# A change to a kernel

A Trainium2 kernel in Tile for eight cores. Each change is traced through the code before it is run; then its result is given, and at the end why.

## The inputs

From the reference program:

~~~python
kernel_name = 'mk_conv_seq_d1_conv_nchw512_372756'
_drawn_inputs = setup_float32
def setup_float32(seed: int = 0):
    np.random.seed(seed)
    _w = jnp.asarray
    def _rec_inputs():
        import jax
        import jax.numpy as jnp
        _gk = jax.random.key(0)
        x = 7.22e-05 + 1 * jax.random.normal(jax.random.fold_in(_gk, 1), (16, 512, 32, 32), jnp.float32)
        return x
    x = _rec_inputs()
    def _L0_conv_setup():
        import jax, jax.numpy as jnp
        import numpy as np
        NUM_GROUPS = 32
        EPS = 1e-06
        NUM_HEADS = 8
        def group_norm32(x, gamma, beta):
            b, c, h, w = x.shape
            xf = x.astype(jnp.float32).reshape(b, NUM_GROUPS, -1)
            mean = xf.mean(axis=-1, keepdims=True)
            var = xf.var(axis=-1, keepdims=True)
            xn = ((xf - mean) * jax.lax.rsqrt(var + EPS)).reshape(b, c, h, w)
            xn = xn * gamma[None, :, None, None] + beta[None, :, None, None]
            return xn.astype(x.dtype)
        key = jax.random.key(0)
        ks = jax.random.split(key, 4)
        b, c, h, w = (16, 512, 32, 32)
        x = jax.random.normal(ks[0], (b, c, h, w), dtype=jnp.float32)
        w_qkv = jax.random.normal(ks[1], (3 * c, c), dtype=jnp.float32) * (1.0 / np.sqrt(c))
        b_qkv = jnp.zeros((3 * c,), dtype=jnp.float32)
        w_proj = jax.random.normal(ks[2], (c, c), dtype=jnp.float32) * (1.0 / np.sqrt(c))
        b_proj = jnp.zeros((c,), dtype=jnp.float32)
        gamma = jnp.ones((c,), dtype=jnp.float32)
        beta = jnp.zeros((c,), dtype=jnp.float32)
        return {'x': x, 'w_qkv': w_qkv, 'b_qkv': b_qkv, 'w_proj': w_proj, 'b_proj': b_proj, 'gamma': gamma, 'beta': beta}
    _L0_conv_all = _L0_conv_setup()
    _L0_conv_in = {k: v for k, v in _L0_conv_all.items() if k in ('w_qkv', 'b_qkv', 'w_proj', 'b_proj', 'gamma', 'beta', )}
    del _L0_conv_all
    return {
        "x": x,
        "L0_conv_w_qkv": _L0_conv_in["w_qkv"],
        "L0_conv_b_qkv": _L0_conv_in["b_qkv"],
        "L0_conv_w_proj": _L0_conv_in["w_proj"],
        "L0_conv_b_proj": _L0_conv_in["b_proj"],
        "L0_conv_gamma": _L0_conv_in["gamma"],
        "L0_conv_beta": _L0_conv_in["beta"],
    }
def setup_float32(seed=0):
    import zlib
    import numpy as np
    out = dict(_drawn_inputs(seed))
    spreads = {'L0_conv_b_qkv': (0.0, 0.1),
     'L0_conv_b_proj': (0.0, 0.1),
     'L0_conv_gamma': (1.0, 0.2),
     'L0_conv_beta': (0.0, 0.1)}
    factors = {}
    for name, (base, spread) in spreads.items():
        noise = np.random.default_rng([zlib.crc32(name.encode()), seed]).standard_normal(out[name].shape)
        drawn = base * np.exp(spread * noise) if base else spread * noise
        out[name] = jnp.asarray(drawn.astype(out[name].dtype))
    for name, factor in factors.items():
        out[name] = (out[name] * factor).astype(out[name].dtype)
    return out
def setup_inputs():
    return {k: jnp.asarray(v).astype(jnp.bfloat16) for k, v in setup_float32(0).items()}
~~~

## The kernel

This version passes the check below.

~~~python
import concourse.bass as bass
import concourse.tile as tile
from concourse import mybir
from concourse.masks import make_identity
from concourse.libnrt import PhysicalAddress
from concourse.kernels.custom_comms.operand import get_peer_info
BF = mybir.dt.bfloat16
F32 = mybir.dt.float32
ACT = mybir.ActivationFunctionType
OP = mybir.AluOpType
ET = mybir.EngineType
L2P = {PhysicalAddress.from_phys(p).to_logical(): PhysicalAddress.from_phys(p) for p in range(128)}
NB = 2
NT = 4
HW = 1024
SCALE = 0.125
EPS = 1e-6
SLICES = {0: [(0, 512), (512, 512)], 1: [(0, 512), (512, 256), (768, 256)]}
def input_shard_spec():
    return {"x": (("core_a", "core_b", "hbm"), None, None, None)}
class Step:
    __slots__ = ("b", "si", "n0", "ns", "pair", "ms", "unit")
class Unit:
    __slots__ = ("b", "si", "n0", "ns", "pair", "steps", "idx", "ptiles")
def build_units():
    units = []
    for b in range(NB):
        combos = []
        if b == 0:
            for pair in range(4):
                for si, (n0, ns) in enumerate(SLICES[b]):
                    combos.append((si, n0, ns, pair))
        else:
            for si, (n0, ns) in enumerate(SLICES[b]):
                for pair in range(4):
                    combos.append((si, n0, ns, pair))
        for si, n0, ns, pair in combos:
            u = Unit()
            u.b, u.si, u.n0, u.ns, u.pair, u.idx = b, si, n0, ns, pair, len(units)
            u.steps = []
            u.ptiles = {}
            units.append(u)
    steps = []
    for u in units:
        per = 512 // u.ns
        for m0 in range(0, 8, per):
            s = Step()
            s.b, s.si, s.n0, s.ns, s.pair, s.unit = u.b, u.si, u.n0, u.ns, u.pair, u
            s.ms = list(range(m0, m0 + per))
            u.steps.append(len(steps))
            steps.append(s)
    return units, steps
def kernel(tc, ins, outs):
    nc = tc.nc
    out = outs[0]
    x, wqkv, bqkv = ins["x"], ins["L0_conv_w_qkv"], ins["L0_conv_b_qkv"]
    wproj, bproj = ins["L0_conv_w_proj"], ins["L0_conv_b_proj"]
    gamma, beta = ins["L0_conv_gamma"], ins["L0_conv_beta"]
    units, steps = build_units()
    pieces = [(b, si, n0, ns) for b in range(NB) for si, (n0, ns) in enumerate(SLICES[b])]
    land = {}
    for b, si, n0, ns in pieces:
        land[b, si] = nc.dram_tensor(f"land_{b}_{si}", [8, 128, NT * ns], BF)
    from contextlib import ExitStack
    with ExitStack() as st:
        def pool(name, bufs=1, **kw):
            return st.enter_context(tc.tile_pool(name=name, bufs=bufs, **kw))
        const = pool("const")
        psS = pool("psS", 2, space=bass.MemoryType.PSUM)
        psA = pool("psA", 2, space=bass.MemoryType.PSUM)
        psM = pool("psM", 2, space=bass.MemoryType.PSUM)
        ppool = pool("ppool", 20)
        work = pool("work", 2)
        opool = pool("opool", 3)
        xs = [const.tile([128, NT, HW], BF, name=f"x{b}") for b in range(NB)]
        xn = [const.tile([128, NT, HW], BF, name=f"xn{b}") for b in range(NB)]
        wT = const.tile([128, NT, 1536], BF, name="wT")
        wpT = const.tile([128, NT, 512], BF, name="wpT")
        qk = [[const.tile([128, 2, HW], BF, name=f"qk{b}_{p}") for p in range(4)] for b in range(NB)]
        vv = [[const.tile([128, 8, 65], BF, name=f"v{b}_{m}") for m in range(8)] for b in range(NB)]
        ident = const.tile([128, 128], BF, name="ident")
        gmat = const.tile([128, 128], F32, name="gmat")
        par = const.tile([24, 128], BF, name="par")
        parT = const.tile([128, 24], F32, name="parT")
        bvb = const.tile([128, 512], BF, name="bvb")
        rzall = const.tile([128, 128], F32, name="rzall")
        def xsrc(b, t):
            return x[b, t * 128:(t + 1) * 128].rearrange("p h w -> p (h w)")
        for t in range(NT):
            eng = nc.sync if t % 2 == 0 else nc.scalar
            eng.dma_start(out=xs[0][:, t], in_=xsrc(0, t))
        nc.scalar.dma_start(out=par[0:4], in_=gamma.rearrange("(t p) -> t p", p=128))
        nc.scalar.dma_start(out=par[4:8], in_=beta.rearrange("(t p) -> t p", p=128))
        nc.scalar.dma_start(out=par[8:12], in_=bproj.rearrange("(t p) -> t p", p=128))
        nc.scalar.dma_start(out=par[12:24], in_=bqkv.rearrange("(t p) -> t p", p=128))
        for k in range(NT):
            for o0, on in ((0, 512), (512, 512)):
                nc.sync.dma_start(out=wT[:, k, o0:o0 + on], in_=wqkv[o0:o0 + on, k * 128:(k + 1) * 128], transpose=True)
        for k in range(NT):
            nc.sync.dma_start(out=wT[:, k, 1024:1536], in_=wqkv[1024:1536, k * 128:(k + 1) * 128], transpose=True)
        for k in range(NT):
            nc.sync.dma_start(out=wpT[:, k, :], in_=wproj[:, k * 128:(k + 1) * 128], transpose=True)
        nc.scalar.dma_start(out=bvb[:], in_=bqkv[1024:1536].rearrange("(a n) -> a n", a=1).to_broadcast([128, 512]))
        for t in range(NT):
            nc.scalar.dma_start(out=xs[1][:, t], in_=xsrc(1, t))
        make_identity(nc, ident[:])
        nc.gpsimd.memset(gmat[:], 1.0 / 16)
        nc.gpsimd.affine_select(out=gmat[:].rearrange("p (g j) -> p g j", j=16), in_=gmat[:].rearrange("p (g j) -> p g j", j=16),
                                pattern=[[-16, 8], [0, 16]], compare_op=OP.is_ge, fill=0.0, base=0, channel_multiplier=1)
        nc.gpsimd.affine_select(out=gmat[:].rearrange("p (g j) -> p g j", j=16), in_=gmat[:].rearrange("p (g j) -> p g j", j=16),
                                pattern=[[16, 8], [0, 16]], compare_op=OP.is_ge, fill=0.0, base=15, channel_multiplier=-1)
        for b in range(NB):
            for m in range(8):
                nc.gpsimd.memset(vv[b][m][:, :, 64:65], 1.0)
        def mm_tile(shape, dtype, name):
            return psM.tile(shape, dtype, name=name, tag="mm")
        ptp = mm_tile([128, 24], BF, "ptp")
        nc.tensor.transpose(ptp[:], par[:], ident[0:24, 0:24])
        nc.vector.tensor_copy(parT[:], ptp[:])
        gT, bT, bpT, bqT = parT[:, 0:4], parT[:, 4:8], parT[:, 8:12], parT[:, 12:24]
        ab = [None, None]
        def stats(b):
            st2 = work.tile([128, NT, 2], F32, name="st2")
            for t in range(NT):
                if b == 0 and t == 3:
                    junk = work.tile([128, HW], BF, name="junk")
                    sums = work.tile([128, 2], F32, name="sums")
                    nc.scalar.activation(junk[:], xs[b][:, t], ACT.Identity, accum_out=sums[:, 0:1])
                    nc.scalar.activation(junk[:], xs[b][:, t], ACT.Square, accum_out=sums[:, 1:2])
                    nc.vector.tensor_scalar(st2[:, t], sums[:], 1.0 / HW, None, op0=OP.mult)
                else:
                    bs = work.tile([128, 2, 6], F32, name="bs")
                    for h in range(2):
                        nc.vector.bn_stats(bs[:, h], xs[b][:, t, h * 512:(h + 1) * 512])
                    mv = work.tile([128, 2], F32, name="mv")
                    nc.vector.bn_aggr(mv[:], bs[:].rearrange("p a f -> p (a f)"))
                    nc.vector.tensor_copy(st2[:, t, 0:1], mv[:, 0:1])
                    nc.vector.scalar_tensor_tensor(st2[:, t, 1:2], mv[:, 0:1], mv[:, 0:1], mv[:, 1:2], op0=OP.mult, op1=OP.add)
            gp = mm_tile([128, NT, 2], F32, "gp")
            nc.tensor.matmul(gp[:].rearrange("p t k -> p (t k)"), gmat[:], st2[:].rearrange("p t k -> p (t k)"), start=True, stop=True)
            gs = work.tile([128, NT, 2], F32, name="gs")
            nc.vector.tensor_copy(gs[:], gp[:])
            var = work.tile([128, NT], F32, name="var")
            nc.vector.tensor_tensor(var[:], gs[:, :, 0], gs[:, :, 0], op=OP.mult)
            nc.vector.tensor_tensor(var[:], gs[:, :, 1], var[:], op=OP.subtract)
            nc.vector.tensor_scalar(var[:], var[:], 0.0, EPS, op0=OP.max, op1=OP.add)
            lnv = work.tile([128, NT], F32, name="lnv")
            nc.scalar.activation(lnv[:], var[:], ACT.Ln)
            nc.scalar.activation(lnv[:], lnv[:], ACT.Exp, scale=-0.5)
            a = work.tile([128, NT], F32, name="a")
            bb = work.tile([128, NT], F32, name="bb")
            nc.vector.tensor_tensor(a[:], lnv[:], gT, op=OP.mult)
            nc.vector.tensor_tensor(bb[:], gs[:, :, 0], a[:], op=OP.mult)
            nc.vector.tensor_tensor(bb[:], bT, bb[:], op=OP.subtract)
            for t in range(NT):
                if b == 0 and t == 2:
                    nc.scalar.activation(xn[b][:, t], xs[b][:, t], ACT.Identity, bias=bb[:, t:t + 1], scale=a[:, t:t + 1])
                elif b == 0 and t < 3:
                    nc.vector.tensor_scalar(xn[b][:, t], xs[b][:, t], a[:, t:t + 1], bb[:, t:t + 1], op0=OP.mult, op1=OP.add)
                else:
                    nc.gpsimd.tensor_scalar(xn[b][:, t], xs[b][:, t], a[:, t:t + 1], bb[:, t:t + 1], op0=OP.mult, op1=OP.add)
        stats(0)
        def f_qk(b, pair, which, half):
            def go():
                ps = mm_tile([128, 512], F32, "qkps")
                ot = which * 4 + pair
                for k in range(NT):
                    nc.tensor.matmul(ps[:], wT[:, k, ot * 128:(ot + 1) * 128], xn[b][:, k, half * 512:(half + 1) * 512],
                                     start=(k == 0), stop=(k == NT - 1))
                nc.vector.tensor_scalar(qk[b][pair][:, which, half * 512:(half + 1) * 512], ps[:], bqT[:, ot:ot + 1], None, op0=OP.add)
            return go
        def f_v(b, m):
            def go():
                ps = mm_tile([128, 512], F32, "vps")
                for k in range(NT):
                    nc.tensor.matmul(ps[:], xn[b][:, k, m * 128:(m + 1) * 128], wT[:, k, 1024:1536],
                                     start=(k == 0), stop=(k == NT - 1))
                nc.vector.tensor_tensor(vv[b][m][:, :, 0:64], ps[:].rearrange("p (h d) -> p h d", d=64),
                                        bvb[:].rearrange("p (h d) -> p h d", d=64), op=OP.add)
            return go
        o_tiles = {}
        oT_tiles = {}
        avs = {}
        zoff = [0]
        def f_av(u, e, j):
            nt = u.ns // 128
            def go():
                if j == 0:
                    avs[u.idx, e] = psA.tile([128, nt, 65], F32, name="av", tag="av")
                av = avs[u.idx, e]
                for m in range(8):
                    pt, off = u.ptiles[m]
                    nc.tensor.matmul(av[:, j], pt[:, e, off + j * 128: off + (j + 1) * 128], vv[u.b][m][:, u.pair * 2 + e, :],
                                     start=(m == 0), stop=(m == 7))
                if j == nt - 1:
                    z0 = zoff[0]
                    zoff[0] += nt
                    rz = rzall[:, z0:z0 + nt]
                    nc.vector.reciprocal(rz, av[:, :, 64])
                    if e == 0:
                        o_tiles[u.idx] = opool.tile([128, nt, 128], BF, name="o", tag="o")
                    nc.vector.tensor_tensor(o_tiles[u.idx][:, :, e * 64:(e + 1) * 64], av[:, :, 0:64],
                                            rz.rearrange("p (n a) -> p n a", a=1).to_broadcast([128, nt, 64]), op=OP.mult)
            return go
        def f_tr(u):
            nt = u.ns // 128
            def go():
                key = (u.b, u.si)
                if key not in oT_tiles:
                    oT_tiles[key] = opool.tile([128, 4, u.ns], BF, name=f"oT{u.ns}", tag="oT")
                tp = mm_tile([128, u.ns], BF, "trps")
                for j in range(nt):
                    nc.tensor.transpose(tp[:, j * 128:(j + 1) * 128], o_tiles[u.idx][:, j], ident[:])
                nc.vector.tensor_copy(oT_tiles[key][:, u.pair], tp[:])
            return go
        y_tiles = {}
        def f_proj(b, si, n0, ns, ct):
            def go():
                key = (b, si)
                if ct == 0:
                    y_tiles[key] = opool.tile([128, NT, ns], BF, name=f"y{ns}", tag="y")
                ps = mm_tile([128, ns], F32, "pjps")
                for k in range(NT):
                    nc.tensor.matmul(ps[:], wpT[:, k, ct * 128:(ct + 1) * 128], oT_tiles[key][:, k], start=(k == 0), stop=(k == NT - 1))
                nc.vector.scalar_tensor_tensor(y_tiles[key][:, ct], ps[:], bpT[:, ct:ct + 1], xs[b][:, ct, n0:n0 + ns], op0=OP.add, op1=OP.add)
                if ct == NT - 1:
                    send(b, si, n0, ns)
            return go
        piece_no = {(b, si): i for i, (b, si, _, _) in enumerate(pieces)}
        cc = st.enter_context(tc.collective(replica_groups=[list(range(8))], shared_outs=[l[:] for l in land.values()], sems=len(pieces)))
        first = [True]
        def send(b, si, n0, ns):
            recv = cc.sems[piece_no[b, si]]
            y = y_tiles[b, si]
            ld = land[b, si]
            for arm in tc.SwitchCoreId(engines=[ET.Pool, ET.SP], n=128):
                r = arm.logical % 8
                base = arm.logical - r
                if r != 0:
                    pi = get_peer_info(arm.pa, L2P[base])
                    cc.remote_dma(ld[r], y[:].rearrange("p t n -> p (t n)"), remote_sem=recv, pid=pi.peer_pid,
                                  routing_id=pi.peer_routing_id, dma_engine_mask=pi.peer_dma_mask)
                else:
                    if first[0]:
                        cc.wait_entry_barrier(synchronizes=[])
                    tot = sum(bin(get_peer_info(L2P[base + q], arm.pa).peer_dma_mask).count("1") for q in range(1, 8))
                    nc.sync.dma_start(out=out[b].rearrange("(t p) h w -> p t (h w)", p=128)[:, :, n0:n0 + ns], in_=y[:])
                    cc.wait_inc(recv, tot, acquire=[ld[:]])
                    for q in range(1, 8):
                        nc.sync.dma_start(out=out[q * 2 + b].rearrange("(t p) h w -> p t (h w)", p=128)[:, :, n0:n0 + ns],
                                          in_=ld[q].rearrange("p (t n) -> p t n", t=NT))
            first[0] = False
        MM = 0.263
        fill = []
        nsteps = len(steps)
        first_unit = {}
        for u in units:
            first_unit.setdefault((u.b, u.pair), u.steps[0])
        bstart = {0: 0, 1: min(u.steps[0] for u in units if u.b == 1)}
        order = 0
        def add(rel, dl, cost, fn):
            fill.append([rel, dl, len(fill), cost, fn])
        for b in range(NB):
            for pair in range(4):
                if b == 0 and pair == 0:
                    continue
                dl = first_unit[b, pair] - 2
                for half in range(2):
                    for which in (1, 0):
                        add(0 if b == 0 else 30, dl - (3 - (half * 2 + 1 - which)), 4 * MM, f_qk(b, pair, which, half))
            for m in range(8):
                add(0 if b == 0 else 30, bstart[b] + 8 - (7 - m), 4 * MM, f_v(b, m))
        lastu = {}
        for u in units:
            lastu[u.b, u.si] = u
            end = u.steps[-1] + 1
            nt = u.ns // 128
            n = len(u.steps)
            for e in range(2):
                for j in range(nt):
                    i = e * nt + j
                    add(end, end + (i * n) // (2 * nt), 8 * 65 / 512 * MM, f_av(u, e, j))
            add(end + n + 1, end + n + 2, nt * 0.066, f_tr(u))
        for (b, si), u in lastu.items():
            end = u.steps[-1] + 1
            n = len(u.steps)
            for ct in range(4):
                add(end + n + 3, end + n + 6 + 4 * ct, 4 * MM * u.ns / 512, f_proj(b, si, u.n0, u.ns, ct))
        S = {}
        def emit_qk(s):
            stp = steps[s]
            t = psS.tile([128, 2, 512], F32, name="s", tag="s")
            S[s] = t
            for i, m in enumerate(stp.ms):
                for e in range(2):
                    q = qk[stp.b][stp.pair]
                    nc.tensor.matmul(t[:, e, i * stp.ns:(i + 1) * stp.ns], q[64 * e:64 * e + 64, 1, m * 128:(m + 1) * 128],
                                     q[64 * e:64 * e + 64, 0, stp.n0:stp.n0 + stp.ns], start=True, stop=True)
        def emit_exp(s):
            stp = steps[s]
            p = ppool.tile([128, 2, 512], BF, name="p", tag="p")
            nc.scalar.activation(p[:], S[s][:], ACT.Exp, scale=SCALE)
            for i, m in enumerate(stp.ms):
                stp.unit.ptiles[m] = (p, i * stp.ns)
        total = sum(f[3] for f in fill)
        pace = total / nsteps * 1.02
        with tc.manual_schedule(engines={ET.PE}):
            for half in range(2):
                for which in (1, 0):
                    f_qk(0, 0, which, half)()
            emit_qk(0)
            acc = 0.0
            for s in range(nsteps):
                if s + 1 < nsteps:
                    emit_qk(s + 1)
                emit_exp(s)
                if s == 12:
                    stats(1)
                while True:
                    avail = [f for f in fill if f[0] <= s]
                    if not avail:
                        break
                    f = min(avail, key=lambda f: (f[1], f[2]))
                    if f[1] > s and acc >= pace * (s + 1):
                        break
                    fill.remove(f)
                    f[4]()
                    acc += f[3]
            for f in sorted(fill, key=lambda f: (f[1], f[2])):
                f[4]()
~~~

## The check

Each version is built for the chip and then run in the instruction-level simulator with its race detector on. The run must end, and the outputs must be finite and agree with the reference within bounds. A version can fail by a data race, a semaphore race, a deadlock, NaN or inf, wrong values, a read of memory that it has not written, or a refusal by the build. The simulator fills memory that was never written with NaN and refuses most reads of bytes that still belong to an earlier tile. Tile gives a tile its slot at its first write; tiles of one tag take their slots in the order in which the code first writes them, while other ready work may be reordered; a deadlock over slots is found when the kernel is built.

## Change 1, to the kernel above

~~~diff
--- before.py
+++ after.py
@@ -26,14 +26,9 @@
     units = []
     for b in range(NB):
         combos = []
-        if b == 0:
+        for si, (n0, ns) in enumerate(SLICES[b]):
             for pair in range(4):
-                for si, (n0, ns) in enumerate(SLICES[b]):
-                    combos.append((si, n0, ns, pair))
-        else:
-            for si, (n0, ns) in enumerate(SLICES[b]):
-                for pair in range(4):
-                    combos.append((si, n0, ns, pair))
+                combos.append((si, n0, ns, pair))
         for si, n0, ns, pair in combos:
             u = Unit()
             u.b, u.si, u.n0, u.ns, u.pair, u.idx = b, si, n0, ns, pair, len(units)
@@ -67,7 +62,7 @@
             return st.enter_context(tc.tile_pool(name=name, bufs=bufs, **kw))
         const = pool("const")
         psS = pool("psS", 2, space=bass.MemoryType.PSUM)
-        psA = pool("psA", 2, space=bass.MemoryType.PSUM)
+        psA = pool("psA", 1, space=bass.MemoryType.PSUM)
         psM = pool("psM", 2, space=bass.MemoryType.PSUM)
         ppool = pool("ppool", 20)
         work = pool("work", 2)
@@ -87,22 +82,20 @@
         def xsrc(b, t):
             return x[b, t * 128:(t + 1) * 128].rearrange("p h w -> p (h w)")
         for t in range(NT):
-            eng = nc.sync if t % 2 == 0 else nc.scalar
-            eng.dma_start(out=xs[0][:, t], in_=xsrc(0, t))
-        nc.scalar.dma_start(out=par[0:4], in_=gamma.rearrange("(t p) -> t p", p=128))
-        nc.scalar.dma_start(out=par[4:8], in_=beta.rearrange("(t p) -> t p", p=128))
-        nc.scalar.dma_start(out=par[8:12], in_=bproj.rearrange("(t p) -> t p", p=128))
-        nc.scalar.dma_start(out=par[12:24], in_=bqkv.rearrange("(t p) -> t p", p=128))
+            nc.sync.dma_start(out=xs[0][:, t], in_=xsrc(0, t))
+        nc.gpsimd.dma_start(out=par[0:4], in_=gamma.rearrange("(t p) -> t p", p=128))
+        nc.gpsimd.dma_start(out=par[4:8], in_=beta.rearrange("(t p) -> t p", p=128))
+        nc.gpsimd.dma_start(out=par[8:12], in_=bproj.rearrange("(t p) -> t p", p=128))
+        nc.gpsimd.dma_start(out=par[12:24], in_=bqkv.rearrange("(t p) -> t p", p=128))
         for k in range(NT):
-            for o0, on in ((0, 512), (512, 512)):
-                nc.sync.dma_start(out=wT[:, k, o0:o0 + on], in_=wqkv[o0:o0 + on, k * 128:(k + 1) * 128], transpose=True)
+            nc.sync.dma_start(out=wT[:, k, 0:1024], in_=wqkv[0:1024, k * 128:(k + 1) * 128], transpose=True)
         for k in range(NT):
             nc.sync.dma_start(out=wT[:, k, 1024:1536], in_=wqkv[1024:1536, k * 128:(k + 1) * 128], transpose=True)
         for k in range(NT):
             nc.sync.dma_start(out=wpT[:, k, :], in_=wproj[:, k * 128:(k + 1) * 128], transpose=True)
-        nc.scalar.dma_start(out=bvb[:], in_=bqkv[1024:1536].rearrange("(a n) -> a n", a=1).to_broadcast([128, 512]))
-        for t in range(NT):
-            nc.scalar.dma_start(out=xs[1][:, t], in_=xsrc(1, t))
+        nc.sync.dma_start(out=bvb[:], in_=bqkv[1024:1536].rearrange("(a n) -> a n", a=1).to_broadcast([128, 512]))
+        nc.sync.dma_start(out=xs[1][:], in_=x[1].rearrange("(t p) h w -> p t (h w)", p=128))
+        st.enter_context(tc.manual_schedule(engines={ET.PE, ET.DVE, ET.Activation, ET.Pool}))
         make_identity(nc, ident[:])
         nc.gpsimd.memset(gmat[:], 1.0 / 16)
         nc.gpsimd.affine_select(out=gmat[:].rearrange("p (g j) -> p g j", j=16), in_=gmat[:].rearrange("p (g j) -> p g j", j=16),
@@ -119,23 +112,24 @@
         nc.vector.tensor_copy(parT[:], ptp[:])
         gT, bT, bpT, bqT = parT[:, 0:4], parT[:, 4:8], parT[:, 8:12], parT[:, 12:24]
         ab = [None, None]
-        def stats(b):
-            st2 = work.tile([128, NT, 2], F32, name="st2")
-            for t in range(NT):
-                if b == 0 and t == 3:
+        st2s = [const.tile([128, NT, 2], F32, name=f"st2_{b}") for b in range(NB)]
+        abt = [const.tile([128, 2, NT], F32, name=f"ab{b}") for b in range(NB)]
+        def stat_tile(b, t):
+            def go():
+                if b == 0 and t == 1:
                     junk = work.tile([128, HW], BF, name="junk")
-                    sums = work.tile([128, 2], F32, name="sums")
-                    nc.scalar.activation(junk[:], xs[b][:, t], ACT.Identity, accum_out=sums[:, 0:1])
-                    nc.scalar.activation(junk[:], xs[b][:, t], ACT.Square, accum_out=sums[:, 1:2])
-                    nc.vector.tensor_scalar(st2[:, t], sums[:], 1.0 / HW, None, op0=OP.mult)
-                else:
-                    bs = work.tile([128, 2, 6], F32, name="bs")
-                    for h in range(2):
-                        nc.vector.bn_stats(bs[:, h], xs[b][:, t, h * 512:(h + 1) * 512])
-                    mv = work.tile([128, 2], F32, name="mv")
-                    nc.vector.bn_aggr(mv[:], bs[:].rearrange("p a f -> p (a f)"))
-                    nc.vector.tensor_copy(st2[:, t, 0:1], mv[:, 0:1])
-                    nc.vector.scalar_tensor_tensor(st2[:, t, 1:2], mv[:, 0:1], mv[:, 0:1], mv[:, 1:2], op0=OP.mult, op1=OP.add)
+                    nc.scalar.activation(junk[:], xs[b][:, t], ACT.Identity, scale=1.0 / HW, accum_out=st2s[b][:, t, 0:1])
+                    nc.scalar.activation(junk[:], xs[b][:, t], ACT.Square, scale=1.0 / 32, accum_out=st2s[b][:, t, 1:2])
+                    return
+                bs = work.tile([128, 2, 6], F32, name="bs")
+                for h in range(2):
+                    nc.vector.bn_stats(bs[:, h], xs[b][:, t, h * 512:(h + 1) * 512])
+                nc.vector.bn_aggr(st2s[b][:, t], bs[:].rearrange("p a f -> p (a f)"))
+                mt = st2s[b][:, t, 0:1]
+                nc.vector.scalar_tensor_tensor(st2s[b][:, t, 1:2], mt, mt, st2s[b][:, t, 1:2], op0=OP.mult, op1=OP.add)
+            return go
+        def stat_fin(b):
+            st2 = st2s[b]
             gp = mm_tile([128, NT, 2], F32, "gp")
             nc.tensor.matmul(gp[:].rearrange("p t k -> p (t k)"), gmat[:], st2[:].rearrange("p t k -> p (t k)"), start=True, stop=True)
             gs = work.tile([128, NT, 2], F32, name="gs")
@@ -144,29 +138,40 @@
             nc.vector.tensor_tensor(var[:], gs[:, :, 0], gs[:, :, 0], op=OP.mult)
             nc.vector.tensor_tensor(var[:], gs[:, :, 1], var[:], op=OP.subtract)
             nc.vector.tensor_scalar(var[:], var[:], 0.0, EPS, op0=OP.max, op1=OP.add)
-            lnv = work.tile([128, NT], F32, name="lnv")
-            nc.scalar.activation(lnv[:], var[:], ACT.Ln)
-            nc.scalar.activation(lnv[:], lnv[:], ACT.Exp, scale=-0.5)
-            a = work.tile([128, NT], F32, name="a")
-            bb = work.tile([128, NT], F32, name="bb")
-            nc.vector.tensor_tensor(a[:], lnv[:], gT, op=OP.mult)
-            nc.vector.tensor_tensor(bb[:], gs[:, :, 0], a[:], op=OP.mult)
-            nc.vector.tensor_tensor(bb[:], bT, bb[:], op=OP.subtract)
-            for t in range(NT):
-                if b == 0 and t == 2:
-                    nc.scalar.activation(xn[b][:, t], xs[b][:, t], ACT.Identity, bias=bb[:, t:t + 1], scale=a[:, t:t + 1])
-                elif b == 0 and t < 3:
-                    nc.vector.tensor_scalar(xn[b][:, t], xs[b][:, t], a[:, t:t + 1], bb[:, t:t + 1], op0=OP.mult, op1=OP.add)
-                else:
-                    nc.gpsimd.tensor_scalar(xn[b][:, t], xs[b][:, t], a[:, t:t + 1], bb[:, t:t + 1], op0=OP.mult, op1=OP.add)
-        stats(0)
+            rstd = work.tile([128, NT], F32, name="rstd")
+            ri = rstd[:].bitcast(mybir.dt.int32)
+            nc.vector.tensor_scalar(ri, var[:].bitcast(mybir.dt.int32), 1, None, op0=OP.logical_shift_right)
+            nc.vector.tensor_scalar(ri, ri, -1, 0x5F3759DF, op0=OP.mult, op1=OP.add)
+            tmp = work.tile([128, NT], F32, name="tmp")
+            for _ in range(3):
+                nc.vector.tensor_tensor(tmp[:], rstd[:], rstd[:], op=OP.mult)
+                nc.vector.scalar_tensor_tensor(tmp[:], tmp[:], -0.5, var[:], op0=OP.mult, op1=OP.mult)
+                nc.vector.scalar_tensor_tensor(rstd[:], tmp[:], 1.5, rstd[:], op0=OP.add, op1=OP.mult)
+            a, bb = abt[b][:, 0], abt[b][:, 1]
+            nc.vector.tensor_tensor(a, rstd[:], gT, op=OP.mult)
+            nc.vector.tensor_tensor(bb, gs[:, :, 0], a, op=OP.mult)
+            nc.vector.tensor_tensor(bb, bT, bb, op=OP.subtract)
+        def xnorm(b, t):
+            a, bb = abt[b][:, 0], abt[b][:, 1]
+            if b == 0 and t == 1:
+                nc.scalar.activation(xn[b][:, t], xs[b][:, t], ACT.Identity, bias=bb[:, t:t + 1], scale=a[:, t:t + 1])
+            elif b == 0:
+                nc.vector.tensor_scalar(xn[b][:, t], xs[b][:, t], a[:, t:t + 1], bb[:, t:t + 1], op0=OP.mult, op1=OP.add)
+            else:
+                nc.gpsimd.tensor_scalar(xn[b][:, t], xs[b][:, t], a[:, t:t + 1], bb[:, t:t + 1], op0=OP.mult, op1=OP.add)
+        for t in range(NT):
+            stat_tile(0, t)()
+        stat_fin(0)
+        for t in (0, 2, 3, 1):
+            xnorm(0, t)
+        KORD = (0, 2, 3, 1)
         def f_qk(b, pair, which, half):
             def go():
                 ps = mm_tile([128, 512], F32, "qkps")
                 ot = which * 4 + pair
-                for k in range(NT):
+                for k in KORD:
                     nc.tensor.matmul(ps[:], wT[:, k, ot * 128:(ot + 1) * 128], xn[b][:, k, half * 512:(half + 1) * 512],
-                                     start=(k == 0), stop=(k == NT - 1))
+                                     start=(k == KORD[0]), stop=(k == KORD[-1]))
                 nc.vector.tensor_scalar(qk[b][pair][:, which, half * 512:(half + 1) * 512], ps[:], bqT[:, ot:ot + 1], None, op0=OP.add)
             return go
         def f_v(b, m):
@@ -186,20 +191,25 @@
             nt = u.ns // 128
             def go():
                 if j == 0:
-                    avs[u.idx, e] = psA.tile([128, nt, 65], F32, name="av", tag="av")
+                    avs[u.idx, e] = psA.tile([128, 2, 512], F32, name="av", tag="av")
                 av = avs[u.idx, e]
                 for m in range(8):
                     pt, off = u.ptiles[m]
-                    nc.tensor.matmul(av[:, j], pt[:, e, off + j * 128: off + (j + 1) * 128], vv[u.b][m][:, u.pair * 2 + e, :],
-                                     start=(m == 0), stop=(m == 7))
+                    for r in range(2):
+                        nc.tensor.matmul(av[:, r, j * 65:(j + 1) * 65], pt[64 * r:64 * r + 64, e, off + j * 128: off + (j + 1) * 128],
+                                         vv[u.b][m][64 * r:64 * r + 64, u.pair * 2 + e, :], start=(m == 0), stop=(m == 7))
                 if j == nt - 1:
                     z0 = zoff[0]
                     zoff[0] += nt
                     rz = rzall[:, z0:z0 + nt]
-                    nc.vector.reciprocal(rz, av[:, :, 64])
+                    os = work.tile([128, nt, 65], F32, name="os", tag="os")
+                    osf = os[:].rearrange("p n d -> p (n d)")
+                    nc.vector.tensor_copy(osf, av[:, 0, 0:nt * 65])
+                    nc.vector.tensor_tensor(osf, osf, av[:, 1, 0:nt * 65], op=OP.add)
+                    nc.vector.reciprocal(rz, os[:, :, 64])
                     if e == 0:
                         o_tiles[u.idx] = opool.tile([128, nt, 128], BF, name="o", tag="o")
-                    nc.vector.tensor_tensor(o_tiles[u.idx][:, :, e * 64:(e + 1) * 64], av[:, :, 0:64],
+                    nc.vector.tensor_tensor(o_tiles[u.idx][:, :, e * 64:(e + 1) * 64], os[:, :, 0:64],
                                             rz.rearrange("p (n a) -> p n a", a=1).to_broadcast([128, nt, 64]), op=OP.mult)
             return go
         def f_tr(u):
@@ -252,14 +262,16 @@
             first[0] = False
         MM = 0.263
         fill = []
+        avq = []
+        other = {}
         nsteps = len(steps)
         first_unit = {}
         for u in units:
             first_unit.setdefault((u.b, u.pair), u.steps[0])
         bstart = {0: 0, 1: min(u.steps[0] for u in units if u.b == 1)}
-        order = 0
         def add(rel, dl, cost, fn):
             fill.append([rel, dl, len(fill), cost, fn])
+        B1REL = 32
         for b in range(NB):
             for pair in range(4):
                 if b == 0 and pair == 0:
@@ -267,9 +279,10 @@
                 dl = first_unit[b, pair] - 2
                 for half in range(2):
                     for which in (1, 0):
-                        add(0 if b == 0 else 30, dl - (3 - (half * 2 + 1 - which)), 4 * MM, f_qk(b, pair, which, half))
+                        late = 8 if (b == 0 and half == 1 and which == 0) else 0
+                        add(0 if b == 0 else B1REL, dl + late - (0 if late else 3 - (half * 2 + 1 - which)), 4 * MM, f_qk(b, pair, which, half))
             for m in range(8):
-                add(0 if b == 0 else 30, bstart[b] + 8 - (7 - m), 4 * MM, f_v(b, m))
+                add(0 if b == 0 else B1REL, bstart[b] + 8 - (7 - m), 4 * MM, f_v(b, m))
         lastu = {}
         for u in units:
             lastu[u.b, u.si] = u
@@ -278,14 +291,12 @@
             n = len(u.steps)
             for e in range(2):
                 for j in range(nt):
-                    i = e * nt + j
-                    add(end, end + (i * n) // (2 * nt), 8 * 65 / 512 * MM, f_av(u, e, j))
-            add(end + n + 1, end + n + 2, nt * 0.066, f_tr(u))
-        for (b, si), u in lastu.items():
-            end = u.steps[-1] + 1
-            n = len(u.steps)
-            for ct in range(4):
-                add(end + n + 3, end + n + 6 + 4 * ct, 4 * MM * u.ns / 512, f_proj(b, si, u.n0, u.ns, ct))
+                    avq.append((end, n, len(avq), u, f_av(u, e, j), e == 1 and j == nt - 1))
+        for t in range(NT):
+            other.setdefault(12 + 3 * t, []).append(stat_tile(1, t))
+        other.setdefault(25, []).append(lambda: stat_fin(1))
+        for t in range(NT):
+            other.setdefault(26, []).append(lambda t=t: xnorm(1, t))
         S = {}
         def emit_qk(s):
             stp = steps[s]
@@ -302,29 +313,45 @@
             nc.scalar.activation(p[:], S[s][:], ACT.Exp, scale=SCALE)
             for i, m in enumerate(stp.ms):
                 stp.unit.ptiles[m] = (p, i * stp.ns)
-        total = sum(f[3] for f in fill)
-        pace = total / nsteps * 1.02
-        with tc.manual_schedule(engines={ET.PE}):
-            for half in range(2):
-                for which in (1, 0):
-                    f_qk(0, 0, which, half)()
-            emit_qk(0)
-            acc = 0.0
-            for s in range(nsteps):
-                if s + 1 < nsteps:
-                    emit_qk(s + 1)
-                emit_exp(s)
-                if s == 12:
-                    stats(1)
-                while True:
-                    avail = [f for f in fill if f[0] <= s]
-                    if not avail:
-                        break
-                    f = min(avail, key=lambda f: (f[1], f[2]))
-                    if f[1] > s and acc >= pace * (s + 1):
-                        break
-                    fill.remove(f)
-                    f[4]()
-                    acc += f[3]
-            for f in sorted(fill, key=lambda f: (f[1], f[2])):
+        def emit_av(s):
+            k = 0
+            while avq and avq[0][0] <= s and (k == 0 or (k == 1 and s - avq[0][2] > avq[0][1]) or s >= nsteps):
+                _, n, i, u, fn, last = avq.pop(0)
+                fn()
+                k += 1
+                if last:
+                    add(s + 1, s + 2, u.ns // 128 * 0.066, f_tr(u))
+                    if lastu[u.b, u.si] is u:
+                        for ct in range(4):
+                            add(s + 2, s + 5 + 2 * ct, 4 * MM * u.ns / 512, f_proj(u.b, u.si, u.n0, u.ns, ct))
+        total = sum(f[3] for f in fill) + 16.8 + 4.2
+        pace = total / nsteps * 1.01
+        GROUP = 2 * 4 * MM
+        for half in range(2):
+            for which in (1, 0):
+                f_qk(0, 0, which, half)()
+        emit_qk(0)
+        acc = 0.0
+        for s in range(nsteps):
+            if s + 1 < nsteps:
+                emit_qk(s + 1)
+            emit_exp(s)
+            emit_av(s)
+            for fn in other.pop(s, []):
+                fn()
+            go = acc + GROUP * 0.99 <= pace * (s + 1)
+            goal = pace * (s + 1)
+            while True:
+                avail = [f for f in fill if f[0] <= s]
+                if not avail:
+                    break
+                f = min(avail, key=lambda f: (f[1], f[2]))
+                if f[1] > s and (not go or acc >= goal):
+                    break
+                go = True
+                fill.remove(f)
                 f[4]()
+                acc += f[3]
+        emit_av(nsteps)
+        for f in sorted(fill, key=lambda f: (f[1], f[2])):
+            f[4]()
~~~

### Trace

1. The hunks in order.
 - `build_units`: batch 0 becomes slice-major, so units 0-3 are slice 0.
 - `psA` goes from 2 bufs to 1.
 - Loads move between the sync, scalar and gpsimd queues; wT 0:1024 is one transpose per k; x[1] is one DMA.
 - `manual_schedule` now covers PE, DVE, Activation and Pool for the rest of the kernel.
 - Statistics split into `stat_tile`, `stat_fin` and `xnorm`, with new tiles `st2s` and `abt`; rsqrt by bit trick and Newton.
 - `f_qk` accumulates in `KORD`.
 - `f_av` splits K into two 64-row halves, into `av[128,2,512]`; new work tile `os`.
 - Scheduling: AV work leaves `fill` for `avq`; batch-1 statistics sit in `other`; late deadlines for some q halves.
 - Main loop: `emit_av(s)` precedes the fill loop.

2. PSUM space. psS: 2 slots of [2,512] fp32, 4 KiB each, 4 banks. psA: 1 slot of 4 KiB, 2 banks. psM: 2 slots, 1 bank each. The sum is 8 banks, which fits exactly.

3. Do the two row halves of `f_av` collide? Row tiles 0 and 64 write `av[:, r, j*65:(j+1)*65]`; r=0 lies in the first 2 KiB and r=1 in the second. The Trainium skill (PSUM) forbids different row tiles in one bank at once; these are two banks. Column j=3 ends at 260, inside 512. `start` at m=0 of j=1 clears the bank's bits, not its data, and group j=0 is finished by then. This closes.

4. Evacuation: `tensor_copy(osf, av[:, 0, ...])`, then an add of one SBUF and one PSUM operand. One PSUM input per instruction, legal on VectorE. The reciprocal reads the summed column 64. With a single psA slot, e=1's first matmul waits for e=0's DVE reads, which are issued earlier in the code. No cycle.

5. Statistics. Identity with scale 1/1024 accumulates the mean; Square with scale 1/32 accumulates x²/1024, the second moment. `bn_aggr` writes mean and variance into `st2s[b][:, t]`, and the next line replaces the variance by mean²+var. All four t are written before `stat_fin(0)`. The seed is 0x5F3759DF minus half the bits; fp32 arithmetic on the integers loses about a hundred units of 2^23, harmless before three Newton steps: tmp = -0.5·r²·var, r = (tmp+1.5)·r. Correct.

6. `KORD` starts at k=0 and stops at k=1, its last element, so one complete group is formed. Batch 0's xn slices are all written by `xnorm(0, t)` for t in (0,2,3,1) before any f_qk. Closed.

7. Late q halves: batch 0, half 1, which 0 has deadline dl+8: for pairs 1, 2, 3 that is 14, 22, 30. Slice 1 starts at unit 4, step 32, and pair 1 is read there at step 40. Pair 0's halves are emitted before the loop. Closed.

8. p slots: unit 0's p tiles are steps 0-7, and its eight AV entries run one per step from s=8 to 15. At s=15 at most 16 p tiles live, under 20. For 256-wide units (n=4) the pop rule catches up from s=104 at two per step, so lag only falls. Fits.

9. Is v written before AV reads it? In the old code both sat in `fill`, and v, with a deadline no later and a smaller index, was chosen first. Now `emit_av(s)` runs before the fill loop of the same s. The v deadlines are `bstart[b] + 8 - (7 - m)`, so for batch 0 m=0..7 gives 1..8. Unit 0 has `end` = 7+1 = 8, so `avq[0][0] <= s` first holds at s=8. The question is whether v7 is emitted by s=7.

10. Pacing by hand. One item costs 4·0.263 = 1.052. Initial fill: batch 0 has 12 qk + 8 v, batch 1 has 16 + 8, 44 items = 46.29. total = 46.29+21 = 67.29; pace = 67.29/128·1.01 = 0.531. `go` needs acc + 2.083 <= 0.531(s+1).
 - s=0: the minimum deadline is 1 (v0), go is false: nothing.
 - s=1: v0 is forced, acc 1.052 < goal 1.062, so v1 follows; acc 2.104; stop.
 - s=2: minimum deadline 3, go false: nothing.
 - s=3: pair 1's k half 0 (deadline 3) and v2 are forced; acc 4.208 against goal 2.12; stop.
 - s=4: pair 1's q half 0 and v3; acc 6.312.
 - s=5: pair 1's k half 1 and v4; acc 8.416.
 - s=6: v5; acc 9.468.
 - s=7: v6; acc 10.52 against goal 4.25. v7 has deadline 8 > 7 and acc >= goal: break.
 So v7 is not emitted by the end of s=7.

11. s=8: `emit_qk(9)`, `emit_exp(8)`, then `emit_av(8)` pops f_av(unit 0, e=0, j=0). Its loop reaches m=7 and reads `vv[u.b][m][64 * r:64 * r + 64, u.pair * 2 + e, :]`, which is `vv[0][7]`, head 0, columns 0:65. Who wrote those bytes? The only earlier write to that tile is `memset(vv[b][m][:, :, 64:65], 1.0)`, column 64. Columns 0:64 come from `f_v(0, 7)`, which the fill loop calls only later in s=8. PE follows code order under manual_schedule, and dependencies follow the code's access history, so the matmul has no writer to wait for; the later DVE write only waits behind this read. The matmul reads bytes never written, on every schedule.

12. Remaining places. Batch 1 has the same deadline shape (v7 at 72, first AV at 72), but pacing may emit it earlier; it cannot be met first. Fill order: f_tr's deadline s+2 precedes f_proj's s+5, so oT is complete before projection. In the last `emit_av(128)` at most two o tiles are pending of three. The legality of a 1024-row transpose is a multiple of 16 rows, 2-byte data, on the sync queue, as the Trainium skill (DMA) asks. No other fault appears.

13. Weighing: the banks, arithmetic and slots close. The read of `vv[0][7]` columns 0:64 before `f_v(0, 7)` is certain and comes at the very first AV group. The memory still holds its NaN fill, so NaN would also follow into av, but the unwritten read itself is met first. The forecast is a failure by a read of never-written memory.

Verdict before the run: it reads memory that it has not written, or goes out of bounds (chance of passing: 4 in 100).

### Result

The version read memory that it had not written, or went out of bounds.

~~~text
concourse.bass_interp.WorkerFailure: Worker process crashed during simulation: 1 (exit code 1), 2 (exit code 1), 3 (exit code 1), 4 (exit code 1), 5 (exit code 1), 6 (exit code 1), 7 (exit code 1), 8 (exit code 1)
Worker 1 raised RuntimeError: Attempt to read data for sbuf tensor v0_7_136 (id: 27) accessed memory that's partially uninitialized
(The other workers' errors are in this exception's `raised`, and on stderr.)
~~~

## Trying a fix

Step 11 already found this fault. The message's v0_7_136 is `vv[0][7]`, and the read is that of `f_av` at s=8. "Partially" fits the memset column 64. One deadline formula serves both batches, so moving every v deadline one step earlier also covers batch 1.

~~~diff
--- before.py
+++ after.py
@@ -283,5 +283,5 @@
                         add(0 if b == 0 else B1REL, dl + late - (0 if late else 3 - (half * 2 + 1 - which)), 4 * MM, f_qk(b, pair, which, half))
             for m in range(8):
-                add(0 if b == 0 else B1REL, bstart[b] + 8 - (7 - m), 4 * MM, f_v(b, m))
+                add(0 if b == 0 else B1REL, bstart[b] + 7 - (7 - m), 4 * MM, f_v(b, m))
         lastu = {}
         for u in units:
~~~

The v deadlines become 0 to 7 and 64 to 71, so the fill loop must emit v7 before `emit_av(8)` and `emit_av(72)`. No tile is added, and PSUM stays at 8 banks. The k and q deadlines still precede their readers. What remains is a fault hidden so far: the integer seed, or the sends under the wider manual schedule. None shows in the count. Chance of passing: 87 in 100.

The patched version passed the check.

The run bears out the one-line patch: with v7 due at 7, the fill loop emits `f_v(0, 7)` before `emit_av(8)`. The patched version was not run on a chip. It cures the fault: the AV matmul now waits for the write of `vv[0][7]`. It gives up one step of slack on each v item, and `emit_av(s)` still precedes the fill loop. Batch 1's half of the formula was never tested alone, so its need is not proven.

## Why change 1 failed

The deciding rule is that a dependency follows the order in which the code issues accesses: a read issued before its writer has nothing to wait for, and the writer waits behind the read.

Before the change, AV and v items shared `fill`, both with deadline 8, and the smaller index broke the tie for v7.

A chip would be harmed: the product would use whatever bytes SBUF held, with the real write ordered behind the read (not run).

The trace in hindsight. The forecast of the trace was right. Steps 9 to 11 decided it, and they hold.

Recounted: 44 items, 46.29, pace 0.531 and 128 steps all hold. One detail is false: in step 8 the two pops per step begin at s=103, not s=104, because after entry 95 the rule already tests entry 96, and 103 - 96 = 7 > 4. The two pops also last only through s=105; from s=106 to s=127 one entry goes per step and the lag holds. It never grows, so the step's conclusion that the p slots suffice stands.

Step 12 left open whether batch 1's v7 is emitted early enough; the patched version moves its deadline to 71, so the runs leave the original batch-1 order undecided. In the simulator, the passing run clears the psA bank split, the bit-trick rsqrt and the 1024-row transposes, all of which the patch keeps. No second fault showed.

To carry over. When a change takes consumers out of a shared deadline queue and emits them ahead of the queue that still holds their producers, check that each producer is emitted before its consumer's first step. A deadline strictly below that step guarantees it if the item's release is also below that step; with an equal deadline only the pacing can still emit the producer in time, since a tie is no longer broken in the producer's favour.
